# A change to a kernel

A Trainium2 kernel in Tile. Each change is traced through the code before it is run; then its result is given, and at the end why.

## The inputs

From the reference program:

~~~python
kernel_name = 'mk_prb_d1_jaxref_r2_cbaa89'
_drawn_inputs = setup_inputs
def setup_inputs(seed: int=0):
    np.random.seed(seed)
    _w = jnp.asarray
    def _L0_attn_setup():
        import jax, jax.numpy as jnp
        import numpy as np
        import math
        D_MODEL = 512
        NUM_HEADS = 16
        D_HEAD = D_MODEL // NUM_HEADS
        N_FREQ = D_HEAD // 2 + 1
        COMPRESSION_RATIO = 0.5
        def _spectral_filter(t, mask):
            tf = jnp.fft.rfft(t, axis=-1)
            tf = tf * mask
            return jnp.fft.irfft(tf, n=t.shape[-1], axis=-1).astype(t.dtype)
        key = jax.random.key(seed)
        k_x, k_qkv, k_out, k_b, k_m = jax.random.split(key, 5)
        B, S = (2, 1024)
        x = jax.random.normal(k_x, (B, S, D_MODEL), dtype=jnp.float32)
        w_qkv = jax.random.normal(k_qkv, (D_MODEL, 3 * D_MODEL), dtype=jnp.float32) / math.sqrt(D_MODEL)
        w_out = jax.random.normal(k_out, (D_MODEL, D_MODEL), dtype=jnp.float32) / math.sqrt(D_MODEL)
        b_out = jax.random.normal(k_b, (D_MODEL,), dtype=jnp.float32) * 0.01
        init_logit = math.log(COMPRESSION_RATIO / (1.0 - COMPRESSION_RATIO))
        mask_logits = init_logit + 0.1 * jax.random.normal(k_m, (N_FREQ,), dtype=jnp.float32)
        return {'x': x, 'w_qkv': w_qkv, 'w_out': w_out, 'b_out': b_out, 'mask_logits': mask_logits}
    _L0_attn_in = _L0_attn_setup()
    def _L0_ffn_setup():
        import jax, jax.numpy as jnp
        import numpy as np
        EXPERT_NUM = 8
        CAPACITY = 100
        key = jax.random.key(seed)
        k1, k2, k3 = jax.random.split(key, 3)
        B, S, H, E = (8, 1024, 512, EXPERT_NUM)
        x = jax.random.normal(k1, (B, S, H), dtype=jnp.float32)
        w_gate = jax.random.normal(k2, (H, E), dtype=jnp.float32) * 0.02
        w_expert = jax.random.normal(k3, (H, H), dtype=jnp.float32) * 0.02
        b_expert = jnp.zeros((H,), dtype=jnp.float32)
        return {'x': x, 'w_gate': w_gate, 'w_expert': w_expert, 'b_expert': b_expert}
    _L0_ffn_in = _L0_ffn_setup()
    _d = {'L0_attn_x': _L0_attn_in['x'], 'L0_attn_w_qkv': _L0_attn_in['w_qkv'], 'L0_attn_w_out': _L0_attn_in['w_out'], 'L0_attn_b_out': _L0_attn_in['b_out'], 'L0_attn_mask_logits': _L0_attn_in['mask_logits'], 'L0_ffn_w_gate': _L0_ffn_in['w_gate'], 'L0_ffn_w_expert': _L0_ffn_in['w_expert'], 'L0_ffn_b_expert': _L0_ffn_in['b_expert']}
    _x0 = _d['L0_attn_x']
    _d['L0_attn_x'] = jax.random.normal(jax.random.fold_in(jax.random.key(seed), 1), (4, 2048, 512), dtype=_x0.dtype)
    del _x0
    return _d
def setup_inputs(seed=0):
    import zlib
    import numpy as np
    out = dict(_drawn_inputs(seed))
    spreads = {'L0_ffn_b_expert': (0.0, 0.8)}
    factors = {'L0_attn_b_out': 6.026, 'L0_attn_mask_logits': 49.429, 'L0_ffn_w_gate': 6.028}
    for name, (base, spread) in spreads.items():
        noise = np.random.default_rng([zlib.crc32(name.encode()), seed]).standard_normal(out[name].shape)
        drawn = base * np.exp(spread * noise) if base else spread * noise
        out[name] = jnp.asarray(drawn.astype(out[name].dtype))
    for name, factor in factors.items():
        out[name] = (out[name] * factor).astype(out[name].dtype)
    return out
~~~

## The kernel

This version passes the check below. Parts that the changes do not touch are left out, as marked.

~~~python
import itertools
import math
from contextlib import ExitStack
from types import SimpleNamespace
import numpy as np
import concourse.bass as bass
import concourse.tile as tile
from concourse import mybir
from concourse._compat import with_exitstack
F32 = mybir.dt.float32
BF16 = mybir.dt.bfloat16
I32 = mybir.dt.int32
AF = mybir.ActivationFunctionType
ALU = mybir.AluOpType
AX = mybir.AxisListType
PSUM = bass.MemoryType.PSUM
DRAM = bass.MemoryType.DRAM
B, S, DM = 4, 2048, 512
H, DH = 16, 32
NF = DH // 2 + 1
E, CAP = 8, 100
P = 128
NT = S // P
NR = DM // P
HG = P // DH
NG = H // HG
QB = 512
NQ = S // QB
TQ = QB // P
SLOTS = E * CAP
ST = -(-SLOTS // P)
NTAB = 4
# ... lines 33 to 38 stand in the diff
def shape_constants():
    d = np.arange(DH)
    angle = 2.0 * np.pi * np.outer(np.arange(NF), d) / DH
    waves = np.concatenate([np.cos(angle), np.sin(angle)])
    waves[[NF, 2 * NF - 1]] = 0.0
    weight = np.full(NF, 2.0 / DH)
    weight[[0, NF - 1]] = 1.0 / DH
    weighted = waves * np.concatenate([weight, weight])[:, None]
    freq = np.stack([np.tile(weighted, (1, P // DH)), np.tile(waves, (1, P // DH))], axis=1)
    i = np.arange(P)
    eye = np.eye(P)
    upto = i[:, None] <= i[None, :]
    same_head = i[:, None] // DH == i[None, :] // DH
    square = np.stack([eye, upto, same_head], axis=1)
    falling = np.broadcast_to(E - np.arange(E), (P, E))
    token = np.arange(NT)[None, :] * P + i[:, None]
    return {
        "c_freq": freq.astype(np.float32),
        "c_square": square.astype(np.float32),
# ... lines 58 to 60 left out
class InOrder:
    def __init__(self, tc, engine):
        self.tc, self.engine = tc, engine
    def __getattr__(self, name):
        act = getattr(self.engine, name)
        def pinned(*args, **kwargs):
            before = len(self.tc.nc.cur_bb.bb.instructions)
            done = act(*args, **kwargs)
            if "dma_start" in name:
                every = self.tc.nc.cur_bb.bb.instructions
                mine = [i for i in every[before:] if i.engine == done.ins.engine and i is not done.ins]
                last = next(i for i in reversed(every[:before]) if i.engine == done.ins.engine)
                for ins in mine:
                    self.tc.add_manual_dep(
                        ins,
                        last.name,
                        mybir.DependencyInfo(mybir.DependencyClass.NoSync, mybir.DependencyReason.DATA),
                        reason="in order",
                    )
                    last = ins
            return self.tc.keep_in_program_order(done)
        return pinned
@with_exitstack
def attention_and_top1_experts(ctx: ExitStack, tc: tile.TileContext, a: dict, out: bass.AP):
# ... lines 85 to 88 left out
    const = ctx.enter_context(tc.tile_pool(name="const", bufs=1))
    rows = a["L0_attn_x"].rearrange("b s d -> (b s) d")
    out_rows = out.rearrange("b s d -> (b s) d")
    dram1 = ctx.enter_context(tc.tile_pool(name="dram1", bufs=1, space=DRAM))
    scratch = ctx.enter_context(tc.tile_pool(name="scratch", bufs=2, space=DRAM))
    psum = ctx.enter_context(tc.tile_pool(name="psum", bufs=1, space=PSUM))
    array = psum.tile([P, 8, QB], F32, name="array")
    turns = itertools.cycle(range(8))
    def bank():
        return array[:, next(turns), :]
    def joined(i, j):
        if j == i + 1:
            return [(slice(0, 2), array[:, i : i + 2, :])]
        return [(slice(0, 1), array[:, i : i + 1, :]), (slice(1, 2), array[:, j : j + 1, :])]
# ... lines 103 to 110 left out
    ident, upto, same_head = (square[:, j, :] for j in range(3))
# ... lines 112 to 115 left out
    power = const.tile([P, NT], F32, name="power")
# ... lines 117 to 119 left out
    seq = ctx.enter_context(tc.tile_pool(name="seq", bufs=1))
    qkv = ctx.enter_context(tc.tile_pool(name="qkv", bufs=2))
    weights = ctx.enter_context(tc.tile_pool(name="weights", bufs=2))
    chunks = ctx.enter_context(tc.tile_pool(name="chunks", bufs=2))
    probs_pool = ctx.enter_context(tc.tile_pool(name="probs", bufs=3))
    work = ctx.enter_context(tc.tile_pool(name="work", bufs=2))
    small = ctx.enter_context(tc.tile_pool(name="small", bufs=1))
    def chunk(name):
        tag, bufs = ("y", 1) if name == "y" else ("xs", None)
        return chunks.tile([P, TQ, DM], F32, tag=tag, name=name, bufs=bufs)
    def probs(odd):
        name = "odd" if odd else "even"
        return probs_pool.tile([P, 2, 2, QB], F32, tag=name, name=name, bufs=3 if odd else 5)
    wd = [dram1.tile([P, NR, 3, P], F32, name=f"wd{c}") for c in range(NG)]
    wg = {}
    raw = {}
    for s in range(2):
        both = probs(s == 1)
        for g in range(NR // 2):
# ... lines 139 to 141 left out
    masked = work.tile([P, DM], F32, tag="num", name="masked")[0 : 2 * NF, 0:P]
    nc.vector.tensor_scalar(masked, freq[:, 0, :], mask[:, 0:1], None, ALU.mult)
    pf = bank()[:, 0:P]
    nc.tensor.matmul(pf, lhsT=masked, rhs=freq[:, 1, :], start=True, stop=True)
    filt = work.tile([P, DM], F32, tag="den", name="filt", bufs=1)[:, 0:P]
    nc.vector.tensor_tensor(filt, pf, same_head, ALU.mult)
    on = SimpleNamespace(sync=nc.sync)
    on.tensor, on.vector, on.scalar, on.gpsimd = (
        InOrder(tc, engine) for engine in (nc.tensor, nc.vector, nc.scalar, nc.gpsimd)
    )
    def filter_steps(c):
        held = {}
        def turned(s):
            if s == 0:
                held["wt"] = probs(c % 2 == 1)
            pt = bank()
            for r in range(NR):
                on.tensor.transpose(
                    pt[:, r * P : (r + 1) * P], raw[s, r // 2][:, r % 2, c * P : (c + 1) * P], ident
                )
            on.vector.tensor_copy(held["wt"][:, s, 0, :], pt)
        def filtered(s):
            pw = bank()
            wt = held["wt"][:, s]
            for r in range(NR):
                at = slice(r * P, (r + 1) * P)
                on.tensor.matmul(pw[:, at], lhsT=wt[:, 0, at], rhs=filt, start=True, stop=True)
            done = pw.rearrange("p (r n) -> p r n", r=NR)
            if c == 0:
                on.scalar.copy(wg[0][:, :, s, :], done)
            else:
                on.scalar.copy(wt[:, 1, :], pw)
                nc.sync.dma_start(out=wd[c][:, :, s, :], in_=wt[:, 1, :].rearrange("p (r n) -> p r n", r=NR))
        return [lambda f=f, s=s: f(s) for s in range(2) for f in (turned, filtered)]
    xnT = seq.tile([P, NR, S], F32, name="xnT")
    def token_stage(b):
        stats = small.tile([P, NT, 6], F32, name="stats")
        mv = small.tile([P, NT, 2], F32, name="mv")
        rstd = small.tile([P, NT], F32, name="rstd")
        shift = small.tile([P, NT], F32, name="shift")
        held = {}
        def load(n, tile=None):
            held[n] = chunk("xs") if tile is None else tile
            on.sync.dma_start(out=held[n], in_=x[b, n])
        def measure(i):
            on.vector.bn_stats(stats[:, i, :], held[i // TQ][:, i % TQ, :])
            on.vector.bn_aggr(mv[:, i, :], stats[:, i, :])
        def bias(i):
            row = held[i // TQ][:, i % TQ, :]
            on.gpsimd.tensor_tensor(row, row, b_out, ALU.add)
        def first_sums(n):
            on.sync.dma_start(out=o[b, n], in_=held[n])
        def scale(first=0, last=NT, shift_on=None):
            at = slice(first, last)
            on.gpsimd.tensor_scalar(rstd[:, at], mv[:, at, 1], EPS, None, ALU.add)
            on.gpsimd.tensor_tensor(rstd[:, at], rstd[:, at], power[:, at], ALU.pow)
            if shift_on:
                shift_on.scalar_tensor_tensor(
                    out=shift[:, at], in0=mv[:, at, 0], scalar=-1.0, in1=rstd[:, at], op0=ALU.mult, op1=ALU.mult
                )
                return
            on.gpsimd.tensor_tensor(shift[:, at], mv[:, at, 0], rstd[:, at], ALU.mult)
            on.gpsimd.tensor_scalar(shift[:, at], shift[:, at], -1.0, None, ALU.mult)
        def normalize(i):
# ... lines 206 to 217 stand in the diff
            for r in range(NR):
                for n in range(NQ):
                    on.tensor.matmul(
                        pg[DH * n : DH * (n + 1), :],
                        lhsT=w_gate[:, r, :],
                        rhs=xnT[:, r, n * QB : (n + 1) * QB],
                        start=(r == 0),
                        stop=(r == NR - 1),
                    )
            held["byx"] = work.tile([P, QB], F32, tag="byx", name="byx", bufs=1)
            on.scalar.copy(held["byx"], pg)
        def by_token():
            pg = bank()
            for t in range(TQ):
                at = slice(t * P, (t + 1) * P)
                on.tensor.transpose(pg[:, at], held["byx"][:, at], ident)
            on.vector.tensor_copy(
                logits.rearrange("p (n t) e -> p n t e", t=TQ),
                pg.rearrange("p (t n e) -> p n t e", t=TQ, n=NQ)[:, :, :, 0:E],
            )
        full = [P, NT, E]
        probs = small.tile(full, F32, name="probs")
        gate = small.tile([P, NT], F32, name="gate")
        first = small.tile([P, NT], F32, name="first")
        top = small.tile([P, NT], F32, name="top")
        total = small.tile([P, NT], F32, name="total")
        slot = small.tile([P, NT], I32, name="slot")
        entry = small.tile([P, NT, 2], F32, name="entry")
        chosen = small.tile(full, F32, name="chosen")
        placed = small.tile(full, F32, name="placed")
        count = small.tile([P, NT], F32, name="count")
        over = small.tile([P, NT], F32, name="over")
        def wide(row):
            return row.unsqueeze(2).to_broadcast(full)
        def in_array(of):
            copy = bank()[:, 0 : NT * E].rearrange("p (i e) -> p i e", e=E)
            on.scalar.copy(copy, of)
            return copy
# ... lines 256 to 261 stand in the diff
            on.vector.reciprocal(total, total)
            on.gpsimd.tensor_tensor(probs, probs, wide(total), ALU.mult)
        def best():
            on.vector.reduce_max(gate, probs, axis=AX.X)
            on.vector.tensor_tensor(chosen, in_array(probs), wide(gate), ALU.is_equal)
        def ranked():
            on.gpsimd.tensor_tensor(chosen, chosen, falling.unsqueeze(1).to_broadcast(full), ALU.mult)
        def first_best():
            on.vector.reduce_max(first, chosen, axis=AX.X)
            on.vector.tensor_tensor(chosen, in_array(chosen), wide(first), ALU.is_equal)
        def place():
            pp = bank()[:, 0 : NT * E]
            on.tensor.matmul(pp, lhsT=upto, rhs=chosen.rearrange("p i e -> p (i e)"), start=True, stop=False)
            before = carry.unsqueeze(1).to_broadcast(full)
            on.tensor.matmul(pp.rearrange("p (i e) -> p i e", e=E), lhsT=ones, rhs=before, start=False, stop=False)
            for i in range(NT - 1):
                later = NT - 1 - i
                on.tensor.matmul(
                    pp[:, (i + 1) * E :].rearrange("p (i e) -> p i e", e=E),
# ... lines 281 to 285 left out
            on.vector.tensor_tensor(placed, pp.rearrange("p (i e) -> p i e", e=E), chosen, ALU.mult)
        def carry_on():
            here = small.tile([P, E], F32, name="here")
            on.vector.reduce_sum(here, chosen.rearrange("p i e -> p e i"), axis=AX.X)
            on.gpsimd.tensor_tensor(carry, carry, here, ALU.add)
        def locate():
            on.vector.reduce_sum(count, placed, axis=AX.X)
            on.gpsimd.tensor_scalar(over, count, float(CAP), float(FAR), ALU.is_gt, ALU.mult)
            on.gpsimd.tensor_tensor(count, count, over, ALU.add)
        def note():
            on.gpsimd.tensor_scalar(over, first, -float(CAP), float(SLOTS - 1), ALU.mult, ALU.add)
            on.gpsimd.tensor_tensor(count, count, over, ALU.add)
            on.gpsimd.tensor_copy(slot, count)
            on.gpsimd.tensor_scalar(entry[:, :, 0], token, float(b * S), None, ALU.add)
            on.gpsimd.tensor_copy(entry[:, :, 1], gate)
        def enter(i):
            on.gpsimd.indirect_dma_start(
                tables[i % NTAB],
                bass.IndirectOffsetOnAxis(ap=slot[:, i : i + 1], axis=0),
                entry[:, i, :],
                None,
# ... lines 307 to 313 stand in the diff
    wo = {}
    def load_qkv_weights(k):
        wg[k] = weights.tile([P, NR, 3, P], F32, name="wg", bufs=1)
        on.sync.dma_start(out=wg[k], in_=wd[k % NG])
    def load_out_weights(k):
        c = k % NG
        wo[k] = weights.tile([P, DM], F32, name="wo")
        on.sync.dma_start(out=wo[k], in_=a["L0_attn_w_out"][c * P : (c + 1) * P, :])
    def columns(out, lhsT, rhs, **flags):
# ... lines 323 to 361 stand in the diff
        for n in range(NQ)
        for m in range(NQ)
        for t in range(TQ)
        for u in (1, 0)
    ]
    parts, negms = {}, {}
    full_blocks = []
    def max_matmuls(item, half):
        k, n, m, t, u = item
        for h in range(2):
            at = DH * (2 * u + h)
            on.tensor.matmul(
                array[:, half[h], :],
                lhsT=qs[k, n][at : at + DH, t * P : (t + 1) * P],
                rhs=ks[k][at : at + DH, m * QB : (m + 1) * QB],
                start=True,
                stop=True,
            )
    def max_reduce(item, half):
        k, n, m, t, u = item
        if (k, n) not in parts:
            parts[k, n] = small.tile([P, HG, TQ, NQ], F32, name="part", bufs=2)
        for heads, scored in joined(*half):
            part = parts[k, n][:, 2 * u : 2 * u + 2, t, m]
            on.vector.reduce_max(part[:, heads], scored, axis=AX.X)
        if (m, t, u) == (NQ - 1, TQ - 1, 0):
            full_blocks.append((k, n))
    negs = {}
    def max_negate(k, n):
        negs[k, n] = small.tile([P, HG * TQ], F32, name="neg")
        part = parts.pop((k, n)).rearrange("p h t m -> p (h t) m")
        on.vector.tensor_reduce(negs[k, n], part, AX.X, ALU.max, negate=True)
    def max_close(k, n):
        pn = bank()[0 : HG * TQ, 0:P]
        on.tensor.matmul(pn, lhsT=negs.pop((k, n)), rhs=ident, start=True, stop=True)
        rest = small.tile([HG * TQ, P], F32, name="rest")
        row = small.tile([HG * TQ, 3, P], BF16, name="row", bufs=2)
        on.scalar.copy(row[:, 0, :], pn)
        on.scalar.copy(rest, pn)
        closed[k, n] = rest, row
    closed = {}
    def max_split(k, n):
# ... lines 404 to 407 left out
        negms[k, n] = qkv.tile([P, QB], BF16, tag="negm", name="negm", bufs=3)
        for i in range(3):
            on.sync.dma_start(out=negms[k, n][i::DH, :], in_=row[:, i, :])
    taken = {}
    def expert_steps():
        def begin():
            w_exp = chunk("w_exp")
            on.sync.dma_start(out=w_exp, in_=a["L0_ffn_w_expert"].rearrange("(r p) n -> p r n", p=P))
            b_exp = work.tile([P, DM], F32, tag="b_exp", name="b_exp", bufs=1)
            on.sync.dma_start(out=b_exp, in_=a["L0_ffn_b_expert"].partition_broadcast(P))
            entries = small.tile([P, NTAB, ST, 2], F32, name="entries")
            for i, table in enumerate(tables):
                on.sync.dma_start(out=entries[:, i], in_=table.rearrange("(t p) c -> p t c", p=P))
            entry = small.tile([P, ST, 2], F32, name="entry1")
            for i, op in enumerate((ALU.min, ALU.max)):
# ... lines 423 to 425 left out
            who = small.tile([P, ST], I32, name="who")
            on.vector.tensor_copy(who, entry[:, :, 0])
            xg = [chunk("xg"), small.tile([P, ST - TQ, DM], F32, name="xg1")]
            for half in xg:
                on.gpsimd.memset(half, 0.0)
            mv = small.tile([P, ST, 2], F32, name="mv1")
            index = [bass.IndirectOffsetOnAxis(ap=who[:, i : i + 1], axis=0) for i in range(ST)]
            bound = {"bounds_check": B * S - 1, "oob_is_err": False}
            taken.update(mv=mv, w_exp=w_exp, b_exp=b_exp, entry=entry, index=index, bound=bound, xg=xg)
        def row(i):
            return taken["xg"][i // TQ][:, i % TQ, :]
        def fetch(i):
            on.gpsimd.indirect_dma_start(row(i), None, rows, taken["index"][i], **taken["bound"])
        def measure(i):
            stats = small.tile([P, 6], F32, name="stats1")
            on.vector.bn_stats(stats, row(i))
            on.vector.bn_aggr(taken["mv"][:, i, :], stats)
        def scale():
            rstd = small.tile([P, ST], F32, name="rstd1")
            on.gpsimd.tensor_scalar(rstd, taken["mv"][:, :, 1], EPS, None, ALU.add)
            on.gpsimd.tensor_tensor(rstd, rstd, power[:, 0:ST], ALU.pow)
            shift = small.tile([P, ST], F32, name="shift1")
            on.gpsimd.tensor_tensor(shift, taken["mv"][:, :, 0], rstd, ALU.mult)
            on.gpsimd.tensor_scalar(shift, shift, -1.0, None, ALU.mult)
            taken.update(rstd=rstd, shift=shift)
        def expert(i):
            if i >= 2:
                at = slice(i - 2, i - 1)
                pe = bank()
                for r in range(NR):
                    on.tensor.matmul(
# ... lines 457 to 460 left out
                        stop=(r == NR - 1),
                    )
                on.vector.tensor_tensor(row(i - 2), pe, taken["b_exp"], ALU.add)
            if 1 <= i <= ST:
                px = bank()
                for r in range(NR):
                    on.tensor.transpose(px[:, r * P : (r + 1) * P], row(i - 1)[:, r * P : (r + 1) * P], ident)
                taken["xt"] = work.tile([P, QB], F32, tag="byx", name="xt", bufs=1)
                on.scalar.copy(taken["xt"], px)
            if i >= 2:
                on.scalar.activation(row(i - 2), row(i - 2), AF.Copy, scale=taken["entry"][:, at, 1])
            if i < ST:
                at = slice(i, i + 1)
                on.scalar.activation(
                    row(i), row(i), AF.Identity, bias=taken["shift"][:, at], scale=taken["rstd"][:, at]
                )
        return begin, fetch, measure, scale, expert
    def gather_row(i):
        taken["sum"] = work.tile([P, DM], F32, tag="byx", name="yg", bufs=1)
        on.gpsimd.indirect_dma_start(taken["sum"], None, out_rows, taken["index"][i], **taken["bound"])
    def add_row(i):
        row = taken["xg"][i // TQ][:, i % TQ, :]
        on.gpsimd.tensor_tensor(row, row, taken["sum"], ALU.add)
    def scatter_row(i):
        row = taken["xg"][i // TQ][:, i % TQ, :]
        on.gpsimd.indirect_dma_start(out_rows, taken["index"][i], row, None, **taken["bound"])
    def scores(k, n, j, u, half):
        for h in range(2):
            at = DH * (2 * u + h)
            on.tensor.matmul(
                half[h],
                lhsT=ks[k][at : at + DH, j * P : (j + 1) * P],
                rhs=qs[k, n][at : at + DH, :],
# ... lines 494 to 496 left out
    def shift(k, n, u, half):
        for h in range(2):
            at = DH * (2 * u + h)
            on.tensor.matmul(
                half[h],
# ... lines 502 to 504 left out
                stop=False,
            )
    def four_heads(out, weights, pr, **flags):
        for h in range(HG):
            at = slice(DH * h, DH * (h + 1))
            on.tensor.matmul(out[at], lhsT=weights(at), rhs=pr[:, h // 2, h % 2, :], **flags)
    def products(k, n, j, tile, num):
        po = bank()
        four_heads(po, lambda at: vs[k][:, j, at], tile, start=True, stop=True)
        if j == 0:
            on.scalar.copy(num, po)
        else:
            on.vector.tensor_tensor(num, num, po, ALU.add)
    def row_sums(tiles):
        pf = bank()
        for tile in tiles:
            four_heads(pf, lambda at: ones[:, 0:DH], tile, start=tile is tiles[0], stop=tile is tiles[-1])
        return pf
    def project(k, ot, t):
# ... lines 524 to 558 stand in the diff
            on.scalar.copy(held["y"][:, t, :], project(k, held["ot"], t))
# ... lines 560 to 568 stand in the diff
        ot = work.tile([P, QB], F32, tag="factor", name="ot", bufs=1)
        den = work.tile([P, QB], F32, tag="den", name="den", bufs=1)
        for t in range(TQ):
            cols = slice(t * P, (t + 1) * P)
            on.vector.reciprocal(den[:, cols], pf[:, cols])
            on.gpsimd.tensor_tensor(ot[:, cols], num[:, cols], den[:, cols], ALU.mult)
        for t in range(TQ):
            on.vector.tensor_tensor(y[:, t, :], y[:, t, :], project(k, ot, t), ALU.add)
            if t % 2 == 1:
                on.sync.dma_start(out=o[b, n, :, t - 1 : t + 1, :], in_=y[:, t - 1 : t + 1, :])
    load, measure, scale, normalize, turn, first_route, first_bias, first_sums = token_stage(0)
    load(0)
    load(1)
    load(2, chunk("y"))
    load(3, probs(False).rearrange("p u h q -> p (u h) q"))
    wg[0] = weights.tile([P, NR, 3, P], F32, name="wg", bufs=1)
    nc.sync.dma_start(out=wg[0][:, :, 2, :], in_=w_qkv[:, :, 2 * DM : 2 * DM + P])
    for c in range(1, NG):
        cols = slice(2 * DM + c * P, 2 * DM + (c + 1) * P)
        nc.sync.dma_start(out=wd[c][:, :, 2, :], in_=w_qkv[:, :, cols])
    filters = [filter_steps(c) for c in range(NG)]
    turned, filtered = ([f[2 * s + i] for f in filters for s in range(2)] for i in range(2))
    for i in range(2 * NG + 1):
        if i < 2 * NG:
            turned[i]()
        if i > 0:
            filtered[i - 1]()
# ... lines 596 to 608 stand in the diff
        measure(TQ + i)
    first_projections[0]()
    scale(2 * TQ, 3 * TQ, on.vector)
    for i in range(2 * TQ, 3 * TQ):
        if i == 3 * TQ - 1:
            first_projections[1]()
        normalize(i)
        measure(TQ + i)
    scale(3 * TQ, NT, on.vector)
    falling = const.tile([P, E], F32, name="falling")
    nc.scalar.dma_start(out=falling, in_=a["c_falling"])
    token = const.tile([P, NT], F32, name="token")
    nc.scalar.dma_start(out=token, in_=a["c_token"])
    w_gate = const.tile([P, NR, DH], F32, name="w_gate")
    nc.gpsimd.memset(w_gate, 0.0)
    nc.scalar.dma_start(out=w_gate[:, :, 0:E], in_=a["L0_ffn_w_gate"].rearrange("(r p) e -> p r e", p=P))
    b_out = const.tile([P, DM], F32, name="b_out")
    nc.scalar.dma_start(out=b_out, in_=a["L0_attn_b_out"].partition_broadcast(P))
    tables = [dram1.tile([ST * P, 2], F32, name=f"table{i}") for i in range(NTAB)]
    nobody = const.tile([P, ST, 2], F32, name="nobody")
    nc.gpsimd.memset(nobody, 0.0)
    nc.gpsimd.memset(nobody[:, :, 0], float(FAR))
# ... lines 631 to 643 stand in the diff
        if i == 30:
            early = small.tile([P, 1], F32, name="early")
            on.scalar.activation(early, ones[:, 0:1], AF.Exp)
        half = next(turns), next(turns)
        max_matmuls(item, half)
        max_reduce(item, half)
        if i in ahead:
            ahead[i]()
        while full_blocks:
            closing[i + 2] = full_blocks.pop(0)
            max_negate(*closing[i + 2])
# ... lines 655 to 664 stand in the diff
    def in_stage(which, *args):
# ... lines 666 to 733 stand in the diff
        for u in range(2):
            engine.tensor_tensor(tile[:, u], tile[:, u], sum_before[:, u], ALU.add)
    pairs, adds, full, splits = {}, {}, {}, {}
    left = None
# ... lines 738 to 744 stand in the diff
            for w in range(NW):
# ... lines 746 to 757 stand in the diff
                        half = bank(), bank()
                        mate = maxima.pop(0) if maxima else None
                        shift(k, n, u, half)
                        if mate:
                            mh = next(turns), next(turns)
                            max_matmuls(mate, mh)
                        scores(k, n, j, u, half)
                        for h in range(2):
                            on.scalar.activation(tiles[j][:, u, h, :], half[h], AF.Exp, scale=SCALE)
                        if mate:
                            max_reduce(mate, mh)
                    while full_blocks:
                        filled = full_blocks.pop(0)
                        max_negate(*filled)
                        full[window + 1] = filled
                    if left:
                        products(*left)
                    left = k, n, j, tiles[j], num
# ... lines 776 to 782 stand in the diff
                    pairs[window + 1] = tiles[even], tiles[odd]
                    if 0 < w:
                        due, engine = (2, on.gpsimd) if maxima else (3, on.vector)
                        adds[window + due] = tiles[even], tiles[even - WIN], engine
                if last and w == NW - 2:
# ... lines 788 to 802 stand in the diff
    "L0_attn_x",
    "L0_attn_w_qkv",
    "L0_attn_w_out",
    "L0_attn_b_out",
    "L0_attn_mask_logits",
    "L0_ffn_w_gate",
    "L0_ffn_w_expert",
    "L0_ffn_b_expert",
]
def kernel(**inputs):
    import concourse.bacc as bacc
    from concourse.bass_utils import run_bass_kernel_spmd
    nc = bacc.Bacc("TRN2", target_bir_lowering=False, num_devices=1)
    host = {n: np.ascontiguousarray(inputs[n]) for n in _INS}
    host.update(shape_constants())
    arrays, args = {}, {}
    for name, value in host.items():
        arrays[f"in_{name}_dram"] = value
        args[name] = nc.dram_tensor(
            f"in_{name}_dram", value.shape, mybir.dt.from_np(value.dtype), kind="ExternalInput"
        ).ap()
    out = nc.dram_tensor("out_0_dram", (B, S, DM), F32, kind="ExternalOutput").ap()
    with tile.TileContext(nc) as tc:
        attention_and_top1_experts(tc, args, out)
    r = run_bass_kernel_spmd(nc, [arrays], core_ids=[0])
    return r.results[0]["out_0_dram"]
~~~

## The check

Each version is built for the chip and then run in the instruction-level simulator with its race detector on. The run must end, and the outputs must be finite and agree with the reference within bounds. A version can fail by a data race, a semaphore race, a deadlock, NaN or inf, wrong values, a read of memory that it has not written, or a refusal by the build. The simulator fills memory that was never written with NaN and refuses most reads of bytes that still belong to an earlier tile. Tile gives a tile its slot at its first write; tiles of one tag take their slots in the order in which the code first writes them, while other ready work may be reordered; a deadlock over slots is found when the kernel is built.

## Change 1, to the kernel above

~~~diff
--- before.py
+++ after.py
@@ -33,6 +33,7 @@
 FAR = 1 << 20
 EPS = 1e-5
 SCALE = 1.0 / math.sqrt(DH)
+PART = 64
 WIN = 2
 NW = NT // WIN
 MAX_AHEAD = 40
@@ -206,12 +207,11 @@
             xn = held[i // TQ][:, i % TQ, :]
             on.scalar.activation(xn, xn, AF.Identity, bias=shift[:, i : i + 1], scale=rstd[:, i : i + 1])
         def turn(i):
-            for j in (i, i + 1):
-                px = bank()
-                xn = held[j // TQ][:, j % TQ, :]
-                for r in range(NR):
-                    on.tensor.transpose(px[:, r * P : (r + 1) * P], xn[:, r * P : (r + 1) * P], ident)
-                on.scalar.copy(xnT[:, :, j * P : (j + 1) * P], px.rearrange("p (r n) -> p r n", r=NR))
+            px = bank()
+            xn = held[i // TQ][:, i % TQ, :]
+            for r in range(NR):
+                on.tensor.transpose(px[:, r * P : (r + 1) * P], xn[:, r * P : (r + 1) * P], ident)
+            on.scalar.copy(xnT[:, :, i * P : (i + 1) * P], px.rearrange("p (r n) -> p r n", r=NR))
         logits = small.tile([P, NT, E], F32, name="logits")
         def score():
             pg = bank()
@@ -256,6 +256,7 @@
         def below_top():
             on.vector.reduce_max(top, logits, axis=AX.X)
             on.gpsimd.tensor_tensor(probs, logits, wide(top), ALU.subtract)
+        def exponentials():
             on.scalar.activation(probs, probs, AF.Exp)
         def divide():
             on.vector.reduce_sum(total, probs, axis=AX.X)
@@ -307,7 +308,7 @@
                 bounds_check=SLOTS - 1,
                 oob_is_err=False,
             )
-        route = [score, by_token, below_top, divide, best, ranked, first_best, place, carry_on, locate, note]
+        route = [score, by_token, below_top, exponentials, divide, best, ranked, first_best, place, carry_on, locate, note]
         route += [lambda i=i: enter(i) for i in range(NT)]
         return load, measure, scale, normalize, turn, route, bias, first_sums
     qs, ks, vs = {}, {}, {}
@@ -323,39 +324,42 @@
         for h in range(HG):
             at = slice(DH * h, DH * (h + 1))
             on.tensor.matmul(out[at], lhsT=lhsT[:, at], rhs=rhs, **flags)
-    def query_key(k, n, s):
-        cols = slice(n * QB, (n + 1) * QB)
-        pq = bank()
+    def query_key(k, n, s, first, last):
+        here, cols = slice(first * P, last * P), slice(n * QB + first * P, n * QB + last * P)
+        pq = bank()[:, here]
         for r in range(NR):
             columns(pq, wg[k][:, r, s, :], xnT[:, r, cols], start=(r == 0), stop=(r == NR - 1))
         if s == 0:
-            qs[k, n] = qkv.tile([P, QB], F32, tag="q", name="q", bufs=5)
-            on.scalar.copy(qs[k, n], pq)
+            if first == 0:
+                qs[k, n] = qkv.tile([P, QB], F32, tag="q", name="q", bufs=5)
+            on.scalar.copy(qs[k, n][:, here], pq)
         else:
-            if n == 0:
+            if n == 0 and first == 0:
                 ks[k] = qkv.tile([P, S], F32, tag="k", name="k")
             on.scalar.copy(ks[k][:, cols], pq)
-    def value(k, n):
-        if n == 0:
+    def value(k, n, first, last):
+        if n == 0 and first == 0:
             vs[k] = qkv.tile([P, NT, P], F32, tag="v", name="v")
         pv = bank()
-        for t in range(TQ):
+        for t in range(first, last):
             i = n * TQ + t
-            tok = slice(t * P, (t + 1) * P)
             for r in range(NR):
                 columns(
-                    pv[:, tok],
+                    pv[:, t * P : (t + 1) * P],
                     xnT[:, r, i * P : (i + 1) * P],
                     wg[k][:, r, 2, :],
                     start=(r == 0),
                     stop=(r == NR - 1),
                 )
-        on.scalar.copy(vs[k][:, n * TQ : (n + 1) * TQ, :], pv.rearrange("p (t d) -> p t d", t=TQ))
-    def projections(k):
+        done = pv[:, first * P : last * P].rearrange("p (t d) -> p t d", d=P)
+        on.scalar.copy(vs[k][:, n * TQ + first : n * TQ + last, :], done)
+    def projections(k, tiles=1):
         order = [(query_key, 0, 1), (query_key, 0, 0)]
         order += [(query_key, n, 1) for n in range(1, NQ)] + [(query_key, 1, 0)]
         order += [(value, n) for n in range(NQ)] + [(query_key, n, 0) for n in range(2, NQ)]
-        return [lambda f=f, at=at: f(k, *at) for f, *at in order]
+        return [
+            lambda f=f, at=at, t=t: f(k, *at, t, t + tiles) for f, *at in order for t in range(0, TQ, tiles)
+        ]
     stream = [
         (k, n, m, t, u)
         for k in range(B * NG)
@@ -524,35 +528,19 @@
         pj = bank()
         columns(pj, ot[:, t * P : (t + 1) * P], wo[k], start=True, stop=True)
         return pj
-    def close_steps(k, n, num, acc):
+    def close_steps(k, n):
         b = k // NG
         held = {}
         def fold():
-            den = work.tile([P, QB], F32, tag="den", name="den", bufs=1)
-            on.scalar.copy(den, row_sums([acc]))
-            held["sums"] = scratch.tile([HG, QB], F32, name="sums")
-            on.sync.dma_start(out=held["sums"], in_=den[0::DH, :])
-        def fold_here():
+            held["den"] = work.tile([P, QB], F32, tag="den", name="den", bufs=1)
             held["factor"] = work.tile([P, QB], F32, tag="factor", name="factor", bufs=1)
-            on.vector.reciprocal(held["factor"], row_sums([acc]))
-        def fetch():
-            held["few"] = small.tile([P, HG * QB // P], F32, name="few", bufs=2)
-            on.sync.dma_start(out=held["few"], in_=held["sums"].rearrange("h (c e) -> (h c) e", e=HG * QB // P))
-        def invert():
-            on.vector.reciprocal(held["few"], held["few"])
-            held["inverse"] = scratch.tile([HG, QB], F32, name="inverse")
-            on.sync.dma_start(
-                out=held["inverse"].rearrange("h (c e) -> (h c) e", e=HG * QB // P), in_=held["few"]
-            )
-        def spread():
-            held["factor"] = work.tile([P, QB], F32, tag="factor", name="factor", bufs=1)
-            for h in range(HG):
-                on.sync.dma_start(
-                    out=held["factor"][DH * h : DH * (h + 1)], in_=held["inverse"][h].partition_broadcast(DH)
-                )
+            on.scalar.copy(held["den"], row_sums([ended[k, n][1]]))
+        def invert(i):
+            at = slice(i * PART, (i + 1) * PART)
+            on.vector.reciprocal(held["factor"][:, at], held["den"][:, at])
         def divide():
             held["ot"] = work.tile([P, QB], F32, tag="ot", name="ot", bufs=1)
-            on.gpsimd.tensor_tensor(held["ot"], num, held["factor"], ALU.mult)
+            on.gpsimd.tensor_tensor(held["ot"], ended[k, n][0], held["factor"], ALU.mult)
         def result(t):
             if t == 0:
                 held["y"] = chunk("y")
@@ -560,9 +548,13 @@
         def add():
             on.gpsimd.dma_start(out=o[b, n], in_=held["y"], accum_op=ALU.add)
         if (k, n) == (B * NG - 1, NQ - 2):
-            return [(3, fold_here), (4, divide), (5, result, 0), (5, result, 1), (6, result, 2), (6, result, 3), (7, add)]
-        steps = [(2, fold), (3, fetch), (4, invert), (5, spread), (7, divide)]
-        return steps + [(8, result, 0), (8, result, 1), (9, result, 2), (9, result, 3), (10, add)]
+            steps = [(7, 1, fold)] + [(8 + i // 2, 0, invert, i) for i in range(QB // PART)]
+            first = 12
+        else:
+            steps = [(5, 1, fold)] + [(6 + i, 0, invert, i) for i in range(QB // PART)]
+            first = 15
+        steps += [(first + t, 1, result, t) for t in range(TQ)]
+        return steps + [(first + TQ - 1 + first % 2, 0, add)], (first - first % 2, divide)
     def close_last(k, n, num, tiles, y):
         b = k // NG
         pf = row_sums(tiles)
@@ -596,13 +588,12 @@
         if 2 * NG - TQ <= i < 2 * NG:
             measure(i - 2 * NG + TQ)
     nc.sync.dma_start(out=wd[0], in_=wg[0])
-    first_projections = projections(0)
+    first_projections = projections(0, TQ)
     scale(0, TQ, on.vector)
     for i in range(TQ):
         normalize(i)
         measure(TQ + i)
-        if i % 2 == 1:
-            turn(i - 1)
+        turn(i)
     scale(TQ, 2 * TQ, on.vector)
     for i in range(TQ, 2 * TQ):
         normalize(i)
@@ -631,13 +622,13 @@
     for table in tables:
         nc.sync.dma_start(out=table.rearrange("(t p) c -> p t c", p=P), in_=nobody)
     load_out_weights(0)
-    ahead = {1: lambda: turn(4), 3: lambda: turn(6), 6: first_projections[2]}
-    ahead.update({9: lambda: turn(8), 11: lambda: turn(10), 14: first_projections[3]})
-    ahead.update({17: lambda: turn(12), 19: lambda: turn(14), 22: first_projections[4]})
+    ahead = {6: first_projections[2], 14: first_projections[3], 22: first_projections[4]}
     ahead.update({28: first_projections[5], 33: first_projections[6]})
-    ahead.update({4 + j: lambda j=j: normalize(12 + j) for j in range(0, 2)})
-    ahead.update({7 + j: lambda j=j: normalize(14 + j) for j in range(0, 2)})
-    first_projections = first_projections[7:]
+    for i, item in ((4, 1), (8, 9), (12, 17)):
+        ahead.update({item + 2 * j: lambda i=i + 2 * j: (turn(i), turn(i + 1)) for j in range(2)})
+    ahead.update({4: lambda: normalize(12), 5: lambda: normalize(13)})
+    ahead.update({7: lambda: normalize(14), 8: lambda: normalize(15)})
+    first_projections = projections(0)[7 * TQ :]
     on.sync = InOrder(tc, nc.sync)
     closing = {}
     for i, item in enumerate(stream[:MAX_AHEAD]):
@@ -655,10 +646,33 @@
         if i in closing:
             max_close(*closing[i])
             max_split(*closing[i])
-    GW = NQ * NW
-    agenda = [[] for _ in range(B * NG * GW + 2 * NW)]
-    def at(window, step, *args):
-        agenda[window].append(lambda: step(*args))
+    HB = NT
+    GH = NQ * HB
+    END = B * NG * GH
+    agenda = [[] for _ in range(END + 2 * HB)]
+    heads = [[] for _ in agenda]
+    costs = [0.0] * len(agenda)
+    ended = {}
+    def at(half, step, *args, cost=0):
+        agenda[half].append(lambda: step(*args))
+        costs[half] += cost
+    def spread(steps, last):
+        def places(level):
+            half, filled, found = 0, {}, []
+            for cost, first, _ in steps:
+                half = max(half, first)
+                while costs[half] + filled.get(half, 0) + cost / 2 > level:
+                    half += 1
+                    if half > last:
+                        return None
+                filled[half] = filled.get(half, 0) + cost
+                found.append(half)
+            return found
+        level = next(v / 16 for v in range(8, 400) if places(v / 16))
+        found = places(level)
+        for (cost, _, step), half in zip(steps, found):
+            at(half, step, cost=cost)
+        return found
     stage = {}
     def begin_stage(b):
         stage["all"] = token_stage(b)
@@ -666,68 +680,95 @@
         stage["all"][which](*args)
     def follow_route(i):
         stage["all"][5][i]()
+    def plan_route(first, step):
+        costs_of = {0: NR, 1: 1, 7: 3}
+        for i in range(ROUTE):
+            at(first + 2 * i, step, i, cost=costs_of.get(i, 0))
     def place_experts(start):
         begin, fetch, measure, scale, expert = expert_steps()
-        first = start + 18
+        first = start + 36
         at(first, begin)
         for i in range(ST):
-            at(first + 1 + i, fetch, i)
-            at(first + 3 + i, measure, i)
-        at(first + 11, scale)
+            at(first + 2 + 2 * i, fetch, i)
+            at(first + 6 + 2 * i, measure, i)
+        at(first + 22, scale)
         for i in range(ST + 2):
-            at(first + 12 + i, expert, i)
+            at(first + 26 + 2 * i, expert, i, cost=(NR if i >= 2 else 0) + (1 if 1 <= i <= ST else 0))
         for i in range(ST):
-            free = start + GW + i * NW + 11
+            free = start + GH + i * HB + 22
             for step in (gather_row, add_row, scatter_row):
                 at(free, step, i)
-                free += 1
+                free += 2
     def plan(k):
         b, c = divmod(k, NG)
-        start = k * GW
+        start = k * GH
         if k == 0:
-            for i, step in enumerate(first_projections):
-                at(i, step)
-            for i, step in enumerate(first_route):
-                at(NW + i, step)
             for n in range(NQ):
-                at(1 + 4 * n, load, n)
+                at(2 + 8 * n, load, n)
                 for i in range(TQ):
-                    at(3 + 4 * n + i // 2, first_bias, n * TQ + i)
-                at(5 + 4 * n, first_sums, n)
-        if k == (B - 1) * NG:
-            place_experts(start)
+                    at(6 + 8 * n + i, first_bias, n * TQ + i)
+                at(12 + 8 * n, first_sums, n)
         if k + 1 == B * NG:
             return
-        at(start + GW // 2, load_out_weights, k + 1)
-        if k + 2 < B * NG:
-            at(start + GW - 2, load_qkv_weights, k + 2)
+        at(start + GH // 2, load_out_weights, k + 1)
+        last = start + GH - 4
+        steps = []
         if k == 0:
-            at(len(first_projections), load_qkv_weights, 1)
-        first, last = len(first_projections) + 2 if k == 0 else 0, GW - 1
+            done = spread([(1, 0, step) for step in first_projections], 15)
+            at(done[-1] + 1, load_qkv_weights, 1)
+            plan_route(20, lambda i: first_route[i]())
+            ready = done[-1] + 3
         if c == NG - 2 and b + 1 < B:
-            at(start + 10, begin_stage, b + 1)
-            for n, (come, go) in enumerate(((11, 19), (15, 23), (20, 28), (24, GW))):
+            at(start + 20, begin_stage, b + 1)
+            for n, (come, go) in enumerate(((22, 38), (30, 46), (40, 56), (48, GH))):
                 at(start + come, in_stage, 0, n)
                 at(start + go, in_stage, 7, n)
             for i in range(NT):
-                at(start + 13 + i + i // 8, in_stage, 1, i)
-                at(start + 14 + i + i // 8, in_stage, 6, i)
-            at(start + GW - 1, in_stage, 2)
-            at(start + GW - 2, in_stage, 0, 0)
-            at(start + GW + 1, in_stage, 0, 1)
-        elif c == NG - 1:
+                at(start + 26 + 2 * i + 2 * (i // 8), in_stage, 1, i)
+                at(start + 28 + 2 * i + 2 * (i // 8), in_stage, 6, i)
+            at(start + GH - 4, in_stage, 2)
+            at(start + GH - 4, in_stage, 0, 0)
+            at(start + GH + 2, in_stage, 0, 1)
+        pieces = projections(k + 1)
+        if c == NG - 1:
+            late = {8: 9, 12: 14}
+            order = [("turn", i) for i in range(8)] + pieces[:4] + [("turn", i) for i in range(8, 12)]
+            order += pieces[4:8] + [("turn", i) for i in range(12, NT)] + pieces[8:]
+            steps, first = [], start + 1
+            for step in order:
+                if isinstance(step, tuple):
+                    i = step[1]
+                    steps.append((1, start + late[i] if i in late else 0, lambda i=i: in_stage(4, i)))
+                else:
+                    steps.append((1, 0, step))
+            steps[0] = (1, first, steps[0][2])
+            done = spread(steps, last)
+            turned = {i: done[order.index(("turn", i))] for i in range(NT)}
+            for i in range(NT):
+                at(turned[i] - 1, in_stage, 3, i)
             for n in (2, 3):
-                at(start + 2 * n - 1, in_stage, 0, n)
-            for i in range(NT):
-                at(start + i // 2 + i // 8, in_stage, 3, i)
-                if i % 2 == 1:
-                    at(start + i // 2 + i // 8 + 1, in_stage, 4, i - 1)
-            for i in range(len(first_route)):
-                at(start + 10 + i, follow_route, i)
-            first, last = 10, GW - 1
-        steps = projections(k + 1)
-        for i, step in enumerate(steps):
-            at(start + first + (last - first) * i // len(steps), step)
+                at(turned[4 * n - 5] + 1, in_stage, 0, n)
+            plan_route(turned[NT - 1] + 2, follow_route)
+        else:
+            done = spread([(1, ready if k == 0 else start, step) for step in pieces], last)
+        if k + 2 < B * NG:
+            at(done[-1] + 1, load_qkv_weights, k + 2)
+    ROUTE = len(first_route)
+    assert ROUTE == 11 + NT + 1
+    for k in range(B * NG):
+        for n in range(NQ):
+            if (k, n) == (B * NG - 1, NQ - 1):
+                continue
+            end = k * GH + (n + 1) * HB
+            steps, (half, divide) = close_steps(k, n)
+            for after, cost, *step in steps:
+                at(end + after, *step, cost=cost)
+            heads[end + half].append(divide)
+    for block in range(1, B * NG * NQ):
+        costs[block * HB - 4] += 0.5
+    place_experts((B - 1) * NG * GH)
+    for k in range(B * NG):
+        plan(k)
     def pair(first, second):
         on.gpsimd.dma_start(out=first, in_=second, accum_op=ALU.add)
     def add_to(tile, sum_before, engine):
@@ -738,7 +779,6 @@
     window = 0
     maxima = stream[MAX_AHEAD:]
     for k in range(B * NG):
-        plan(k)
         for n in range(NQ):
             num = work.tile([P, QB], F32, tag="num", name="num")
             tiles = {}
@@ -746,12 +786,12 @@
                 even, odd = w * WIN, w * WIN + 1
                 if window in splits:
                     max_split(*splits.pop(window))
+                for step in heads[2 * window]:
+                    step()
                 if window in pairs:
                     pair(*pairs.pop(window))
                 if window in adds:
                     add_to(*adds.pop(window))
-                here = agenda[window]
-                cut = (len(here) + 1) // 2
                 for j in (even, odd):
                     tiles[j] = probs(j == odd)
                     for u in range(2):
@@ -776,7 +816,7 @@
                     if j == even and window in full:
                         splits[window + 1] = full.pop(window)
                         max_close(*splits[window + 1])
-                    for step in here[:cut] if j == even else here[cut:]:
+                    for step in agenda[2 * window + (j == odd)]:
                         step()
                 last = (k, n) == (B * NG - 1, NQ - 1)
                 if not last or w < NW - 2:
@@ -788,15 +828,11 @@
                     y = chunk("xs")
                     on.sync.dma_start(out=y, in_=o[B - 1, n])
                 window += 1
-            if not last:
-                for after, *step in close_steps(k, n, num, tiles[NT - WIN]):
-                    at(window + after, *step)
+            ended[k, n] = num, tiles[NT - WIN]
     products(*left)
     add_to(*adds.pop(window))
-    for step in agenda[window]:
-        step()
     close_last(k, n, num, [tiles[j] for j in (NT - 4, NT - 3, NT - 2, NT - 6, NT - 1)], y)
-    for steps in agenda[window + 1 :]:
+    for steps in agenda[2 * window :]:
         for step in steps:
             step()
 _INS = [
~~~

### Trace

1. The diff in order.
   - `PART = 64`: width of a reciprocal piece.
   - `turn(i)`: one token tile per call, one bank, into `xnT`.
   - `exponentials` is split from `below_top`; the route has 12 steps plus 16 `enter`.
   - `query_key`, `value`, `projections`: pieces of `tiles` token tiles; tags `q` (bufs=5), `k` and `v` (pool bufs=2).
   - `close_steps`: the DRAM path through `sums`, `few` and `inverse` goes; `den`, `factor`, `ot`, `y` (one buffer each) remain.
   - `ahead`: pairs of `turn` calls.
   - `agenda` is now per half window (one j), with `heads`, `costs`, `spread`, `plan_route`, `place_experts` and `plan` all run before the main loop.
   - Main loop: runs `heads[2 * window]` and `agenda[2 * window + (j == odd)]`, and stores `ended`.

2. `turn` and the prologue. The first loop calls `turn(i)` directly after `normalize(i)`, i = 0..3. `ahead` calls `turn(4), turn(5)` at item 1, 6 and 7 at 3, 8..11 at 9 and 11, 12..15 at 17 and 19. `normalize(12)`..`(15)` come at items 4, 5, 7, 8, all before 17. Every column of `xnT` is still written before its projection (items 6, 14, 22). Closed.

3. Piece writes. `pq = bank()[:, here]` and `qs[k, n][:, here]` cover columns first*128 to last*128; first = 0, 1, 2, 3 fill 512. `value` copies only the columns its matmuls wrote, `pv[:, first * P : last * P]`. With tiles = 4 the old shape returns. No unwritten PSUM column is read.

4. Does `close_steps` still find a finished sum? Block end is E. The last add onto `tiles[14]` runs at the head of window E/2+1 or E/2+2, half E+4 at latest; `fold` is at E+5. The `even` tag has 5 slots, so the tile of window E/2+4 (half E+8) takes that slot, after `fold`. The eight `invert` pieces fill 8*64 = 512 columns at E+6..E+13, `divide` stands in `heads[E+14]`, results at E+15..E+18, `add` at E+19. The next `fold` is at E+21 and the next `y` at E+31, while `num` of block n+2 is first written from E+16 on. For the penultimate block: fold 7, inverts 8..11, divide 12, results 12..15, add 15. All names are written before they are read, and the single buffers hold.

5. Route count: 12 + 16 = 28 equals `11 + NT + 1`, so the assert holds.

6. Token stage for c = 2: loads at 22, 30, 40, 48 and stores at 38, 46, 56, 64 alternate over two `xs` slots; tile 2 loads at 40 after the store at 38, tile 3 at 48 after 46. The last measure is at 26+30+2 = 58, `scale` at 60. Closed.

7. Now `spread`, run by hand. Constants: HB = 16, GH = 64. Each block adds cost 1 at E+5 and at E+15..E+18, and 0.5 at halves 16*block-4. An empty half admits one step at level 1.0 (0 + 1/2), and two from level 1.5 (1 + 1/2 = 1.5). A half of cost 1 admits one at level 1.5. A half of cost 0.5 admits one.

8. For c = 3 there are 64 steps from start+1. Level 1.5 puts turns 0..7 at +1, +2, +3, +3, +4, +4, +5, +6, four pieces at +6..+8, turns 8..11 at +9 and +10, four more pieces at +11..+13, then turns 12..15 at +14, +14, +15, +16. Load 1 is at +2 and `normalize(4)` at +3; loads 2 and 3 are at +4 and +7, after the turns that release their slots. The route then begins at +18. These orders hold.

9. k = 0: 20 remaining pieces in halves 0..15 need two per half, so the last is at 9 and half 10 loads `wg[1]`. `ready` is 12. `plan_route(20, ...)` adds 4 at 20, 1 at 22 and 3 at 34 before the next call.

10. The 48 pieces of `projections(1)` go in halves 12..60. One per half does not fit: 49 halves less 20, 21, 22, 31-34, 37, 47-50, 53 leave 36. So the level is 1.5 and placement is greedy from the front. Cumulative count: 12:1, 13:3, 14:5, 15:7, 16:9, 17:11, 18:13, 19:15, 20:15, 21:16, 22:17, 23:19, 24:21, 25:23, 26:25, 27:27, 28:28, 29:30, 30:32, 31:33, 32:34, 33:35, 34:35, 35:37, 36:39, 37:40, 38:42, 39:44, 40:46.

11. Which slot does each `q` need? The order gives `(query_key, 1, 0)` pieces 20..23, `(query_key, 2, 0)` pieces 40..43 and `(query_key, 3, 0)` pieces 44..47. With bufs=5, `qs[1, n]` is the tile of index 4+n and takes the slot of index n-1. `qs[1, 1]` follows `qs[0, 0]`, read through half 15: piece 20 is at 24, safe. `qs[1, 2]` follows `qs[0, 1]`, read through 31: piece 40 is at 38, safe. `qs[1, 3]` follows `qs[0, 2]`, which `scores` reads (`rhs=qs[k, n][at : at + DH, :]`) in halves 32..47. Piece 44 is at half 40. Its first write is issued eight halves too early.

12. Could the copy simply wait? It is `on.scalar.copy`, pinned in program order. The Exp activations of halves 41..47 are behind it on ScalarE, whose queue the Trainium skill's PSUM page calls strict FIFO. The `scores` of half 47 need banks from the eight-bank rotation, and those are freed by these Exps. The copy waits for the scores of half 47, and those scores wait for Exps behind the copy: a cycle. No spare `q` slot exists, since `qs[0, 2]`, `qs[0, 3]`, `qs[1, 0]`, `qs[1, 1]` and `qs[1, 2]` hold all five.

13. Middle trip for comparison: k = 1 starts at `start`, 61 halves less 19 occupied leave 42 for 48 pieces, so level 1.5 again. Counts: +0:1, +1:2, +2:3, +3:5, +4:7, +5:8, +6:10, +11:20, so piece 20 (`qs[2, 1]`) lands at +12, while `qs[1, 0]` is read through +15. The same cycle recurs. The old spacing put step 5 at window 12 (half 24) there, and for k = 0 step 11 at window 7+22 = 29 (half 58), both past the reads.

14. Weighing: closing steps, route and token stage hold. The early `q` allocation depends on fixed build-time numbers and the pinned order, so it is met on every schedule, at the build's slot allocation. The forecast is a deadlock over the `q` slots.

Verdict before the run: it deadlocks (chance of passing: 6 in 100).

### Result

The version deadlocked.

~~~text
DeadlockException: Deadlock detected!
Tile wg_3160 (needed by I-3161, InstDMACopy from kernel.py::69) is waiting for a slot of tag 'wg' (without tag= or offset=, a tile's tag is its name) of pool 'weights' (bufs=1); all of that tag's slots are held by wg_1344.
Tile q_3049 (needed by I-3050, InstTensorCopy from kernel.py::69) is waiting for a slot of tag 'q' (without tag= or offset=, a tile's tag is its name) of pool 'qkv' (bufs=5); all of that tag's slots are held by q_1114, q_1237, q_1551, q_2125, q_2923.
If the tiles on a line above must be live at the same time, raise bufs= for their tag or give some of them another tag.
  line 861, in kernel: with tile.TileContext(nc) as tc:
~~~

## Trying a fix

Steps 11 and 12 found it. `q_3049` is `qs[1, 3]`, whose first piece `spread` puts at half 40; its slot is `qs[0, 2]`'s, `q_1114`, read through half 47. `wg_3160` queues behind the same stall. Step 13's `qs[k + 1, 1]` needs the same bound in later trips.

~~~diff
--- before.py
+++ after.py
@@ -731,4 +731,5 @@
             at(start + GH + 2, in_stage, 0, 1)
         pieces = projections(k + 1)
+        free = {5 * TQ: start + HB, 10 * TQ: start + 2 * HB, 11 * TQ: start + 3 * HB}
         if c == NG - 1:
             late = {8: 9, 12: 14}
@@ -741,5 +742,5 @@
                     steps.append((1, start + late[i] if i in late else 0, lambda i=i: in_stage(4, i)))
                 else:
-                    steps.append((1, 0, step))
+                    steps.append((1, free.get(pieces.index(step), 0), step))
             steps[0] = (1, first, steps[0][2])
             done = spread(steps, last)
@@ -751,5 +752,6 @@
             plan_route(turned[NT - 1] + 2, follow_route)
         else:
-            done = spread([(1, ready if k == 0 else start, step) for step in pieces], last)
+            base = ready if k == 0 else start
+            done = spread([(1, free.get(i, base), step) for i, step in enumerate(pieces)], last)
         if k + 2 < B * NG:
             at(done[-1] + 1, load_qkv_weights, k + 2)
~~~

Pieces 20, 40 and 44 now start no earlier than +16, +32 and +48, after the last scores on `qs[k, 0]`, `qs[k, 1]` and `qs[k, 2]`. Level 1.5 still suffices: pieces 44..47 land at +48..+51, before +60 and before their maxima at +92. The `wg` load moves to +52, after its readers. Trips with turns or experts count out alike. The remaining risk is a second fault in the rewritten agenda that the deadlock hid. Chance of passing: 85 in 100.

The patched version passed the check.

The run confirms that three lower bounds clear the `q` deadlock and that nothing later in the agenda fails the check; it was not run on a chip. The patch cures the fault. It gives up front filling where a bound binds: in the first trip no piece stands in halves 40 to 47. Each bound is at least one half later than needed, since a half's agenda follows its scores. No assert ties the indices to the order in `projections`.

## Why change 1 failed

The rule comes from the code: with `bufs=5`, a `q` tile's first write waits for the last reader of the tile five places earlier, so that reader must not in turn wait for anything pinned behind the write. ScalarE's copies and Exps are pinned in one order and share the rotating banks with the scores, so a write issued halves ahead of that reader closes a cycle. Issuing the write after that reader rules the cycle out. Before the change, the even division `first + (last - first) * i // len(steps)` kept the late query pieces behind those readers; no explicit bound did.

On a chip. The build stops while the instructions are being ordered, so no program exists and nothing reaches a chip.

The trace in hindsight. The forecast was right. Steps 10 to 12 decided it: the greedy counts recount (46 by half 40), and the holders in step 12 match the message's five. Two points are inexact. In step 2 `turn(i)` is not directly after `normalize(i)`, since `measure(TQ + i)` stands between them. In step 11 the write is seven halves early, not eight, because the agenda of half 47 already follows that half's scores. Neither changes the verdict. Step 13's claim for k = 1 recounts, but the build stopped before it could show. The blocked `wg` tile was not foreseen; it follows from the same `q`. The patched version keeps what steps 2 to 6 trace and also the `spread` of step 7, with later starts for three pieces, so those hid no fault that the check meets.

To carry over. When a scheduler that places allocation steps changes from even spacing to front filling, compute for each tile of a shared tag the half of its first write and the last access, read or write, of the tile whose slot it takes, with the engine order in between.
